# A change to a kernel

A Trainium2 kernel in raw Bass. Each change is traced through the code before it is run; then its result is given, and at the end why.

## The inputs

The reference program's inputs, by name, type and shape:

~~~text
x: float32 [12500, 32]
src: int32 [400000]
dst: int32 [400000]
edge_attr_4: float32 [400000, 4]
edge_attr_8: float32 [400000, 8]
L0_gnn_W1: float32 [8, 64]
L0_gnn_b1: float32 [64]
L0_gnn_W2: float32 [64, 64]
L0_gnn_b2: float32 [64]
L0_gnn_W3: float32 [64, 256]
L0_gnn_b3: float32 [256]
L0_gnn_Ws: float32 [8, 8]
L0_gnn_Wv: float32 [8, 8]
L1_gnn_attn_w: float32 [64]
~~~

## The kernel

This version passes the check below. Parts that the changes do not touch are left out, as marked.

~~~python
from contextlib import ExitStack
import concourse.bass as bass
from concourse import mybir
ALU = mybir.AluOpType
ACT = mybir.ActivationFunctionType
AX = mybir.AxisListType.X
F32 = mybir.dt.float32
I32 = mybir.dt.int32
P = 128
N, D = 12500, 32
E = 400000
T = E // P
MUL, NB, HR = 8, 8, 64
NTP = 4 * MUL * MUL
GT = 6
GC = GT * P
HC = GC // 2
SLOTS = 4
HALF = SLOTS // 2
ITERS = T // (GT * SLOTS)
CT = SLOTS * GT
PIECE = 8
LAST = ITERS * SLOTS
LAST_T = ITERS * CT
REST = T - LAST_T
# ... lines 26 to 28 left out
NJ = 98
NPAD = P * NJ
LASTJ = N - (P - 1) * NJ
FIRSTS = 800
ROW = E // FIRSTS
SEARCHES = 101
assert 0 < LASTJ <= NJ and NJ + 2 <= SEARCHES < ITERS and SEARCHES % 2 == 1
TW = D + 1
SW = D + 2
BT = 25
BLOCKS = T // BT
PAIRS = BLOCKS // 2
assert BLOCKS == 2 * PAIRS + 1
NBATCH = 7
BJ = NJ // NBATCH
SJ = 512 // D
PT = 2
GT1 = BT - PT
PC = PT * P
BC = BJ * TW
ROUND = 12582912.0
assert NBATCH * BJ == NJ and BC <= 512 and PT <= 3
TPAD = (ITERS + 1) * SLOTS * GT
# ... lines 52 to 57 stand in the diff
EPS = 1e-5
def build(nc, x, x_wide, x_t, src, src_pe, src_rows, dst, dst_firsts, dst_edges, sh, radial_t, w1, b1, w2, b2, w3, b3, w_self,
          attn, base, nodes, out):
    dst_v = dst.rearrange("(p t) -> p t", p=P)
    dst_rows = dst.rearrange("(r c) -> r c", c=ROW)
    scan0 = nc.dram_tensor("scan0", (E, D), F32, kind="Internal").ap()
    scan1 = nc.dram_tensor("scan1", (E, SW), F32, kind="Internal").ap()
    table = nc.dram_tensor("table", (NPAD, TW), F32, kind="Internal").ap()
    qrows = nc.dram_tensor("qrows", (BLOCKS + 2, PC), F32, kind="Internal").ap()
    starts = nc.dram_tensor("starts", (E, 1), F32, kind="Internal").ap()
    scan0_v = scan0.rearrange("(p t) d -> p t d", p=P)
# ... lines 69 to 76 stand in the diff
        def pb(name, shape):
            return ctx.enter_context(nc.psum_tensor(name, shape, F32))
        def sem(name):
            return ctx.enter_context(nc.semaphore(name))
        w1s = sb("w1s", [2 * NB, P])
        b1s = sb("b1s", [P, 1])
        w2s = sb("w2s", [P, P])
# ... lines 84 to 87 left out
        bases = sb("bases", [P, 1 + BJ + NBATCH + 1])
        iota = bases[:, 1:1 + BJ]
        near_bias = bases[:, 1 + BJ:1 + BJ + NBATCH]
        one = bases[:, 1 + BJ + NBATCH:]
        ident = sb("ident", [P, P])
        big = sb("big", [P, TPAD * 4])
        sh_v = big[:, :].rearrange("p (c k t) -> p c k t", k=4, t=CT)
        xts = big[0:D, 0:NPAD].rearrange("d (j p) -> d j p", j=NJ)
        pen = big[:, 0:T]
        fill = big[:, T:2 * T]
# ... lines 98 to 104 stand in the diff
        hid2 = early[:, SLOTS * HC:2 * SLOTS * HC].rearrange("p (b c) -> p b c", b=2)
        rows = early[:, 2 * SLOTS * HC:2 * SLOTS * HC + SLOTS * GT * XW].rearrange("p (k t c) -> p k t c", k=SLOTS, t=GT)
        near = [early[:, i * PC:(i + 1) * PC] for i in range(2)]
        qb = [early[:, (2 + i) * PC:(3 + i) * PC] for i in range(2)]
        hot = [early[:, 4 * PC + i * NBATCH * PC:4 * PC + (i + 1) * NBATCH * PC].rearrange("p (g e) -> p g e", g=NBATCH)
               for i in range(2)]
        hid1 = sb("hid1", [P, HC])
        hv = sb("hv", [P, 2, HALF * GT, 3 * MUL])
        bprod = sb("bprod", [P, HALF * GT, 3, MUL])
        PA = GT * MUL * 3 * MUL
        prod_f = sb("prod", [P, 2 * 2 * PA])
        prod_a = [prod_f[:, 2 * i * PA:(2 * i + 1) * PA] for i in range(2)]
        prod_b = [prod_f[:, (2 * i + 1) * PA:(2 * i + 2) * PA] for i in range(2)]
        red = sb("red", [P, NC, MUL, CT])
        tmp = sb("tmp", [P, 3, MUL, CT])
        msgs_f = sb("msgs", [P, 120 * D])
        sums_f = sb("sums", [P, 120 * D])
        keep8 = sb("keep8", [P, 2, PIECE * CT])
        def msgs(m, tiles):
# ... lines 124 to 136 stand in the diff
        junk = sb("junk", [P, FIRSTS])
        nodes_s = sb("nodes_s", [P, SEARCHES + 1])
        firsts_less = sb("firsts_less", [P, SEARCHES + 1])
        junk_row = sb("junk_row", [P, ROW])
        half_firsts = sb("half_firsts", [P, 1])
        row_i = sb("row_i", [P, 1], I32)
        dst_row = sb("dst_row", [P, ROW], I32)
        rows_all = [sb(f"rows_all{i}", [P, NJ + 1]) for i in range(2)]
        cnt_all = sb("cnt_all", [P, SEARCHES])
        upto = [sb(f"upto{i}", [P, NJ + 1]) for i in range(2)]
        end_f = sb("end_f", [P, NJ])
        end_i = sb("end_i", [P, NJ], I32)
        start_i = sb("start_i", [P, NJ], I32)
        deg = sb("deg", [P, NJ])
        has = sb("has", [P, NJ])
        has_w = sb("has_w", [P, NJ])
        firsts_r = sb("firsts_r", [TW, P], I32)
        lasts_r = sb("lasts_r", [TW, P], I32)
        cont_r = sb("cont_r", [TW, P])
        chain_r = sb("chain_r", [TW, P])
        contpen_r = sb("contpen_r", [TW, P])
        chainpen_r = sb("chainpen_r", [TW, P])
        fcount = sb("fcount", [P, 1])
        first_i = sb("first_i", [P, 1], I32)
        cr = [sb(f"cr{i}", [TW, P]) for i in range(6)]
        carry = sb("carry", [P, 2, TW])
        ends = sb("ends", [P, 2, TW])
        edge_row = sb("edge_row", [P, SW])
        edge_new = sb("edge_new", [P, SW])
        pm = sb("pm", [P, 4])
        agg0 = msgs_f[:, 0:NJ * D].rearrange("p (j w) -> p j w", j=NJ)
        agg1 = msgs_f[:, 0:NJ * SW].rearrange("p (j w) -> p j w", j=NJ)
# ... lines 169 to 175 stand in the diff
        score = sb("score", [P, 2, BT])
        diff = sb("diff", [P, 2, BT])
        got_f = [msgs_f[:, i * TW * BT:(i + 1) * TW * BT] for i in range(2)]
        got = [a.rearrange("p (f t) -> p f t", t=BT) for a in got_f]
        decay_f = msgs_f[:, 2 * TW * BT:3 * TW * BT]
        decay = decay_f.rearrange("p (f t) -> p f t", t=BT)
        enter1 = sb("enter1", [P, 1])
        run_at, run_size = 2 * BT * TW, 2 * (BT + 1) * SW
        run = prod_f[:, run_at:run_at + run_size].rearrange("p (k t w) -> p k t w", k=2, w=SW)
        picked_at = run_at + run_size
        picked = [prod_f[:, picked_at + i * BC:picked_at + (i + 1) * BC].rearrange("p (a w) -> p a w", a=BJ)
                  for i in range(2)]
        hid = pb("hid", [P, 2, 512])
        tpw = [pb(f"tpw{i}", [P, 3 * 512]) for i in range(2)]
        def tpw_v(b):
            return tpw[b][:, 0:GT * NTP].rearrange("p (t c) -> p t c", t=GT)
        acc_f = [tpw[i][:, 0:TW * BT] for i in range(2)]
        acc = [a.rearrange("p (f t) -> p f t", t=BT) for a in acc_f]
# ... lines 194 to 200 stand in the diff
        idx_in = [sem(f"idx_in{i}") for i in range(2)]
        rad_in = [sem(f"rad_in{i}") for i in range(2)]
        rows_in = [sem(f"rows_in{i}") for i in range(2)]
        layers_done, hid_ready = sem("layers_done"), sem("hid_ready")
        tpw_ready, tpw_used = sem("tpw_ready"), sem("tpw_used")
        hv_ready, bprod_ready, b_ready = sem("hv_ready"), sem("bprod_ready"), sem("b_ready")
        red_ready, scaled, msgs_ready = sem("red_ready"), sem("scaled"), sem("msgs_ready")
        sums_ready, sums_stored = sem("sums_ready"), [sem(f"sums_stored{i}") for i in range(2)]
        entered = sem("entered")
        keep_ready, keep8_ready, scanned = sem("keep_ready"), sem("keep8_ready"), sem("scanned")
        firsts_counted, row_ready, dst_row_in = sem("firsts_counted"), sem("row_ready"), sem("dst_row_in")
        row_counted = sem("row_counted")
        vec_step, masks_ready, nodes_ready = sem("vec_step"), sem("masks_ready"), sem("nodes_ready")
        to_pe, from_pe, to_act, from_act = sem("to_pe"), sem("from_pe"), sem("to_act"), sem("from_act")
        x_t_in, self_ready = sem("x_t_in"), sem("self_ready")
        edge_row_in, edge_row_out = sem("edge_row_in"), sem("edge_row_out")
        edge_new_ready = sem("edge_new_ready")
        batch_in = [[sem(f"batch{l}_in{i}") for i in range(NBATCH)] for l in range(2)]
        h1_ready, table_out, starts_out = sem("h1_ready"), sem("table_out"), sem("starts_out")
        fill_in, out_ready, out_stored = sem("fill_in"), sem("out_ready"), sem("out_stored")
        idx1_in = [sem(f"idx1_in{i}") for i in range(2)]
        ring_in = [sem(f"ring_in{i}") for i in range(2)]
        ring_used, block_step, exp_ready, row0_ready = sem("ring_used"), sem("block_step"), sem("exp_ready"), sem("row0_ready")
        pe_edges_in, qrows_ready, qrows_out = sem("pe_edges_in"), sem("qrows_ready"), sem("qrows_out")
        qb_in = [sem(f"qb_in{i}") for i in range(2)]
        near_ready, hot_ready = sem("near_ready"), sem("hot_ready")
        found_ready, found_used = sem("found_ready"), sem("found_used")
        mask_ready, picked_ready = sem("mask_ready"), sem("picked_ready")
        run_ready, run_stored = sem("run_ready"), [sem(f"run_stored{i}") for i in range(2)]
        decay_ready = sem("decay_ready")
        added, scanned1 = sem("added"), sem("scanned1")
        block = ctx.enter_context(nc.Block())
        @block.sync
        def _(sp):
# ... lines 235 to 242 stand in the diff
                sp.dma_start(b1s[units, :], b1).then_inc(weights_in, 16)
                sp.dma_start(b2s[units, :], b2).then_inc(weights_in, 16)
            sp.wait_ge(blocks_cleared, 2)
            for half in range(2):
# ... lines 247 to 270 stand in the diff
                    at = it * (SLOTS * HC) + (SLOTS + h * HALF) * HC
                    sp.wait_ge(rows_in[h], it * (16 * GT * HALF) + 16 * GT * HALF)
                    sp.dma_start(idx[:, h * HALF:(h + 1) * HALF, :],
                                 src[:, bass.ds(nxt, HALF * GT)]).then_inc(idx_in[h], 16)
                    sp.wait_ge(layers_done, it * SLOTS + (h + 1) * HALF)
                    sp.dma_start(rad[:, h * HALF:(h + 1) * HALF, :],
                                 radial_t[:, bass.ds(at, HALF * HC)]).then_inc(rad_in[h], 16)
            def store_sums(it, m):
                sp.wait_ge(sums_ready, it + 1)
                sp.dma_start(scan0_v[:, bass.ds(it * CT, CT), :], sums[m]).then_inc(sums_stored[m], 16)
            sp.wait_ge(qrows_ready, 1)
            sp.dma_start(qrows, row_q).then_inc(qrows_out, 16)
# ... lines 283 to 293 left out
            sp.dma_start(scan0_v[:, LAST_T:T, :], sums[0][:, 0:REST, :]).then_inc(sums_stored[0], 16)
            for h in range(2):
                sp.wait_ge(rad_in[h], 16 * (ITERS + 1))
            sp.wait_ge(qrows_out, 16)
            for b in range(NBATCH):
                sp.wait_ge(h1_ready, b + 1)
                if b == 0:
                    for k in range(2):
                        sp.dma_start(qb[k], qrows[k:k + 1, :].to_broadcast([P, PC])).then_inc(qb_in[k], 16)
                sp.dma_start(table_v[:, b * BJ:(b + 1) * BJ, :],
                             h1[0:P, b * BJ:(b + 1) * BJ, :]).then_inc(table_out, 16)
            sp.wait_ge(starts_out, 16 * NJ)
            sp.wait_ge(self_ready, -(-NJ // SJ))
            sp.dma_start(fill, starts_v).then_inc(fill_in, 16)
            def next_block(b, pair, k):
                sp.wait_ge(near_ready, b * NBATCH + NBATCH)
                sp.dma_start(qb[k], qrows[bass.ds(b + 2, 1), :].to_broadcast([P, PC])).then_inc(qb_in[k], 16)
                sp.wait_ge(ring_in[k], pair * (16 * GT1) + 16 * GT1)
                sp.dma_start(idx1[:, k, :], src[:, bass.ds(b * BT + 2 * BT, BT)]).then_inc(idx1_in[k], 16)
            def store_block(b, k):
                sp.wait_ge(run_ready, b + 1)
                sp.dma_start(scan1_v[:, bass.ds(b * BT, BT), :], run[:, k, 1:BT + 1, :])\
                  .then_inc(run_stored[k], 16)
            with sp.Fori(0, PAIRS) as pair:
                for k in range(2):
                    next_block(pair * 2 + k, pair, k)
                    store_block(pair * 2 + k, k)
# ... lines 321 to 332 stand in the diff
            for k in range(2):
                sp.wait_ge(qb_in[k], 16 * (PAIRS + 1))
        @block.gpsimd
        def _(pool):
            def gather(dest, source, index):
                return pool.indirect_dma_start(out=dest, out_offset=None, in_=source,
# ... lines 339 to 356 left out
            def gather_block(b, pair, k):
                pool.wait_ge(ring_used, b + 1)
                pool.wait_ge(found_ready, b * PT + 2 * PT)
                pool.wait_ge(idx1_in[k], pair * 16 + 16)
                pool.nop(nofuse=True)
                for t in range(GT1):
                    gather(ring[:, k, t, :], table[:, :], idx1[:, k, t:t + 1]).then_inc(ring_in[k], 16)
# ... lines 364 to 368 left out
            def gather_nodes(agg, scan, layer):
                for j in range(NJ):
                    gather(agg[:, j, :], scan[:, :], end_i[:, j:j + 1])\
                        .then_inc(batch_in[layer][j // BJ], 16)
# ... lines 373 to 387 left out
            pool.affine_select(out=ident[:, :], in_=ident[:, :], compare_op=ALU.not_equal, fill=1.0,
                               base=0, pattern=[[-1, P]], channel_multiplier=1).then_inc(ident_ready, 1)
# ... lines 390 to 396 left out
            for j in range(NJ):
                if j % BJ == 0:
                    pool.wait_ge(h1_ready, j // BJ + 1)
# ... lines 400 to 404 left out
            gather_block(BLOCKS - 1, PAIRS, 0)
# ... lines 406 to 410 left out
        def _(pe):
# ... lines 412 to 416 left out
                pe.wait_ge(hid_ready, g + 1)
                pe.matmul(hid[:, 1, 0:HC], w2s[:, :], hid1[:, :], start=True, stop=True)
                layer1((it + 1) if k == SLOTS - 1 else it, (k + 1) % SLOTS)
            def layer3(g, b):
                pe.wait_ge(tpw_used, g + 1)
                for t in range(GT):
# ... lines 423 to 433 stand in the diff
                    layer3(g, k % 2)
                    layers(g + 2, it + 1 if k + 2 >= SLOTS else it, (k + 2) % SLOTS)
            layer3(LAST, 0)
            turns = [0]
            def turn(out_ap, in_ap, size):
                turns[0] += 1
# ... lines 440 to 445 left out
            pe.wait_ge(x_in, 16 * 3)
            pe.wait_ge(tpw_used, LAST + 3)
            for j in range(NJ):
# ... lines 449 to 452 left out
                if at == SJ - 1 or j == NJ - 1:
                    mm.then_inc(self_ready, 1)
            def find_rows(b, k):
                pe.wait_ge(hot_ready, b * NBATCH + NBATCH + 2)
                for i in range(PT):
                    pe.wait_ge(found_used, b * PT + i + 1)
                    for g in range(NBATCH):
                        mm = pe.matmul(found[i][:, 0:BC], hot[k][:, g, i * P:(i + 1) * P],
                                       h1[:, g * BJ:(g + 1) * BJ, :].rearrange("p j w -> p (j w)"),
# ... lines 462 to 465 left out
            turn(hid[0:1, 1, 0:P], filled[:, T - 1:T], P)
# ... lines 467 to 470 left out
            turn(hid[0:TW, 1, 0:P], ends[:, 0, :], P)
            turn(hid[0:TW, 1, P:2 * P], ends[:, 1, :], P)
            turn(hid[:, 1, 0:TW], cr[5][:, :], TW)
            turn(hid[:, 1, P:P + TW], cr[4][:, :], TW)
        @block.scalar
        def _(act):
# ... lines 477 to 490 left out
            def count_firsts(it):
                act.activation(junk[:, :], firsts[:, :], ACT.Sign, bias=nodes_s[:, bass.ds(it + 1, 1)], scale=-1.0,
                               accum_out=firsts_less[:, bass.ds(it + 1, 1)]).then_inc(firsts_counted, 1)
            def choose_row(it):
                act.wait_ge(firsts_counted, it + 1)
                act.nop(nofuse=True)
                act.activation(row_i[:, :], firsts_less[:, bass.ds(it, 1)], ACT.Relu, bias=half_firsts[:, :],
                               scale=0.5).then_inc(row_ready, 1)
            def count_row(it):
                act.wait_ge(dst_row_in, it * 16 + 16)
                act.nop(nofuse=True)
# ... lines 502 to 515 stand in the diff
                               ACT.Copy).then_inc(keep8_ready, 1)
            def collect(it, m, before, tiles):
                act.wait_ge(scanned, it + 2)
                act.wait_ge(sums_stored[m], before * 16 + 16)
                act.activation(sums[m][:, 0:tiles, :], msgs(m, tiles).rearrange("p d t -> p t d"), ACT.Copy)\
                   .then_inc(sums_ready, 1)
            def iteration(it, m, before, searching, ahead=HALF):
                for k in range(SLOTS):
                    g = it * SLOTS + k
                    hidden(g + 2, k % 2)
                    if k % HALF == HALF - 1:
# ... lines 527 to 544 stand in the diff
                iteration(pair * 2 + 2, 0, pair, True)
            with act.Fori(SEARCHES // 2, ITERS // 2 - 1) as pair:
                iteration(pair * 2 + 1, 1, pair, False)
                iteration(pair * 2 + 2, 0, pair, False)
            iteration(ITERS - 1, 1, ITERS // 2 - 1, False, 1)
            collect(ITERS - 1, 1, ITERS // 2 - 1, CT)
            spread_keep(ITERS, 0, REST)
# ... lines 552 to 559 left out
            def exponents(b, k):
# ... lines 561 to 563 left out
                act.activation(decay[:, :, 1:], diff[:, 0, 1:].unsqueeze(1).to_broadcast([P, TW, BT - 1]), ACT.Exp)\
                   .then_inc(decay_ready, 1)
            def rows_out(b, k):
                act.wait_ge(scanned1, b + 1)
                act.activation(run[:, k, 1:, 0:TW], got[k].rearrange("p f t -> p t f"), ACT.Copy)\
                   .then_inc(run_ready, 1)
            def one_hot(b, pair, k):
                act.wait_ge(qb_in[k], pair * 16 + 16)
                act.wait_ge(found_ready, b * PT + PT)
# ... lines 573 to 590 left out
            exponents(BLOCKS - 1, 0)
            rows_out(BLOCKS - 1, 0)
# ... lines 593 to 598 left out
        def _(dve):
            done = [0]
            def link(ins):
                done[0] += 1
                ins.then_inc(vec_step, 1)
                dve.wait_ge(vec_step, done[0])
            asked = {"pe": 0, "act": 0}
            def turned(n=1):
                asked["pe"] += n
                dve.wait_ge(from_pe, asked["pe"])
            def applied(n=1):
                asked["act"] += n
                dve.wait_ge(from_act, asked["act"])
# ... lines 612 to 622 stand in the diff
                dve.sem_inc(sums_stored[m], 16)
            dve.sem_inc(ring_used, 2)
            dve.sem_inc(found_used, PT)
            dve.sem_inc(found_ready, 2 * PT)
            dve.sem_inc(hot_ready, 2)
            for k in range(2):
                dve.sem_inc(run_stored[k], 16)
            def slot(integers, quotient, temporary):
                link(dve.tensor_copy(quotient, integers))
                link(dve.tensor_scalar(temporary, quotient, 1.0 / BJ, -(BJ - 1) / (2.0 * BJ), ALU.mult, ALU.add))
                link(dve.tensor_scalar(temporary, temporary, ROUND, None, ALU.add))
                return dve.tensor_scalar(temporary, temporary, -ROUND, None, ALU.add)
# ... lines 635 to 653 stand in the diff
                dve.wait_ge(hv_ready, n + 1)
                dve.tensor_tensor(
                    bprod[:, 0:tiles, :, :], hv[:, h, 0:tiles, :].rearrange("p t (i u) -> p t i u", i=3),
                    sh1.rearrange("p o i t -> p (o t) i").unsqueeze(3).to_broadcast([P, tiles, 3, MUL]),
                    ALU.mult).then_inc(bprod_ready, 1)
            def bsum_end(n, h, count=HALF):
                slots, tiles = slice(h * HALF, h * HALF + count), count * GT
# ... lines 661 to 664 left out
            def products(g, k, b, n):
# ... lines 666 to 669 left out
                dve.tensor_tensor(
                    prod_a[b].rearrange("p (t w u) -> p t w u", t=GT, w=MUL),
                    w[:, :, 0:3 * MUL * MUL].rearrange("p t (w u) -> p t w u", w=MUL),
                    rows[:, k, :, 0:3 * MUL].unsqueeze(2).to_broadcast([P, GT, MUL, 3 * MUL]), ALU.mult)
                tiles = slice(k % HALF * GT, (k % HALF + 1) * GT)
                dve.tensor_tensor(
                    prod_b[b].rearrange("p (t i w u) -> p t i w u", t=GT, i=3, w=MUL),
                    w[:, :, 3 * MUL * MUL:].rearrange("p t (w u) -> p t w u", w=MUL).unsqueeze(2)
                    .to_broadcast([P, GT, 3, MUL, MUL]),
                    hv[:, k // HALF, tiles, :].rearrange("p t (i u) -> p t i u", i=3).unsqueeze(3)
                    .to_broadcast([P, GT, 3, MUL, MUL]),
# ... lines 681 to 688 left out
            def messages(it, m, tiles):
                sh_c = sh_v[:, bass.ds(it, 1), :, 0:tiles].rearrange("p o k t -> p (o k) t")
                sh0 = sh_c[:, 0:1, :].to_broadcast([P, MUL, tiles])
                dve.wait_ge(red_ready, it + 1)
                for i in range(3):
                    dve.tensor_tensor(tmp[:, i, :, 0:tiles], red[:, 1, :, 0:tiles],
                                      sh_c[:, 1 + i:2 + i, :].to_broadcast([P, MUL, tiles]), ALU.mult)
# ... lines 696 to 704 left out
            def carry_in(it, m, tiles):
# ... lines 706 to 708 left out
                dve.scalar_tensor_tensor(out=first, in0=msgs(1 - m, CT)[:, :, CT - 1],
                                         scalar=enter[:, bass.ds(it, 1)], in1=first,
                                         op0=ALU.mult, op1=ALU.add).then_inc(entered, 1)
            def scan(it, m, part, tiles):
                piece = msgs_f[:, m * CT * D + part * PIECE * tiles:m * CT * D + (part + 1) * PIECE * tiles]
                if part == 0:
                    dve.wait_ge(entered, it + 1)
                    dve.wait_ge(keep8_ready, it + 1)
                ins = dve.tensor_tensor_scan(piece, keep8[:, m, 0:PIECE * tiles], piece, 0.0, ALU.mult, ALU.add)
                if (part + 1) * PIECE == D:
                    ins.then_inc(scanned, 1)
            def groups(it, m, behind, ahead=HALF):
                for k in range(SLOTS):
# ... lines 722 to 727 stand in the diff
                        carry_in(behind, 1 - m, CT)
                    red_k = reduce(g, k)
                    if k % HALF == HALF - 1:
                        bsum_end(it * 2 + h + 1, 1 - h, ahead if h else HALF)
                    if behind is not None:
                        scan(behind, 1 - m, k, CT)
                    if k == SLOTS - 1:
# ... lines 735 to 744 stand in the diff
            groups(ITERS - 1, 1, ITERS - 2, 1)
            products(LAST, 0, 0, 2 * ITERS)
            carry_in(ITERS - 1, 1, CT)
            for part in range(D // PIECE):
                scan(ITERS - 1, 1, part, CT)
            reduce(LAST, 0).then_inc(red_ready, 1)
            dve.wait_ge(sums_ready, ITERS - 1)
# ... lines 752 to 758 left out
            link(dve.tensor_copy(keep[:, 0:T:CT], enter[:, :]))
            dve.sem_inc(to_pe, 1)
            link(dve.memset(cont_r[:, 0:1], 0.0))
            link(dve.tensor_tensor(cont_r[:, 1:P], firsts_r[:, 1:P], lasts_r[:, 0:P - 1], ALU.is_equal))
            link(dve.tensor_tensor(chain_r[:, :], firsts_r[:, :], lasts_r[:, :], ALU.is_equal))
# ... lines 764 to 766 left out
            link(dve.tensor_scalar(msgs_f[:, 0:T], dstf[:, :], dstf[:, 0:1], 0.0, ALU.is_equal, ALU.add,
                                   accum_out=fcount[:, :]))
            dve.scalar_tensor_tensor(out=first_i[:, :], in0=fcount[:, :], scalar=-1.0, in1=bases[:, 0:1],
                                     op0=ALU.add, op1=ALU.add).then_inc(masks_ready, 1)
            def carry_sums(width):
# ... lines 772 to 775 left out
                link(dve.memset(cr[2][0:width, 0:1], 0.0))
                link(dve.tensor_tensor(cr[2][0:width, 1:P], cr[1][0:width, 0:P - 1],
                                       cont_r[0:width, 1:P], ALU.mult))
                dve.sem_inc(to_pe, 1)
                turned()
            carry_sums(D)
            dve.wait_ge(edge_row_in, 16)
# ... lines 783 to 788 stand in the diff
            link(dve.tensor_scalar(rows_all[1][:, :], rows_all[0][:, :], 0.0, None, ALU.max))
            link(dve.scalar_tensor_tensor(out=upto[1][:, :], in0=rows_all[1][:, :], scalar=float(ROW),
                                          in1=upto[0][:, :], op0=ALU.mult, op1=ALU.add))
            link(dve.tensor_scalar(end_i[:, :], upto[1][:, 1:], -1.0, 0.0, ALU.add, ALU.max))
            dve.sem_inc(nodes_ready, 1)
            link(dve.tensor_tensor(deg[:, :], upto[1][:, 1:], upto[1][:, 0:NJ], ALU.subtract))
            link(dve.tensor_scalar(has[:, :], deg[:, :], 1.0, None, ALU.min))
            link(dve.tensor_scalar(has_w[:, :], has[:, :], 1.0 / 16.0, None, ALU.mult))
            link(dve.tensor_scalar(end_f[:, :], has[:, :], -float(ABSENT), float(ABSENT), ALU.mult, ALU.add))
            link(dve.tensor_tensor(start_i[:, :], upto[1][:, 0:NJ], end_f[:, :], ALU.add))
            link(dve.memset(tval[:, :], 0.0))
            dve.wait_ge(x_in, 16 * 3)
            for n in range(-(-NJ // SJ)):
                dve.wait_ge(self_ready, n + 1)
                cols = min(SJ, NJ - n * SJ)
                bank_ap = hid[:, 0, :] if n == 6 else bank(n)
                part = xs[:, n * SJ:n * SJ + cols, :]
                last = dve.scalar_tensor_tensor(out=part, in0=bank_ap[:, 0:cols * D].rearrange("p (j d) -> p j d", d=D),
# ... lines 807 to 809 left out
            link(dve.tensor_scalar(pen, keep[:, :], BIG, -BIG, ALU.mult, ALU.add))
            def bc(a):
                return a.unsqueeze(2).to_broadcast([P, BJ, D])
            vv = [a[0:P, :, :] for a in v]
            qq = [a[0:P, :] for a in q]
            def layernorm(dest):
                link(dve.tensor_reduce(qq[0], vv[1], AX, ALU.add))
                link(dve.tensor_scalar(qq[1], qq[0], 1.0 / D, None, ALU.mult))
                link(dve.tensor_tensor(vv[0], vv[1], bc(qq[1]), ALU.subtract))
                link(dve.tensor_tensor(vv[2], vv[0], vv[0], ALU.mult))
                link(dve.tensor_reduce(qq[0], vv[2], AX, ALU.add))
                link(dve.tensor_scalar(qq[2], qq[0], 1.0 / D, EPS, ALU.mult, ALU.add))
                dve.sem_inc(to_act, 1)
                applied()
                link(dve.reciprocal(qq[4], qq[3]))
                return dve.tensor_tensor(dest, vv[0], bc(qq[4]), ALU.mult)
            for b in range(NBATCH):
                js = slice(b * BJ, (b + 1) * BJ)
                dve.wait_ge(batch_in[0][b], 16 * BJ)
                link(dve.tensor_tensor(vv[0], agg0[0:P, js, :], bc(has_w[0:P, js]), ALU.mult))
                link(dve.tensor_tensor(vv[1], vv[0], xs[0:P, js, :], ALU.add))
                link(layernorm(h1[0:P, js, 0:D]))
                for a, dest in ((0, h1[0:P, js, D:TW].rearrange("p j o -> p (j o)")), (1, tval[0:P, js])):
                    link(dve.tensor_tensor(
                        vv[2], h1[0:P, js, 0:D],
                        attns[0:P, a * D:(a + 1) * D].unsqueeze(1).to_broadcast([P, BJ, D]), ALU.mult))
                    link(dve.tensor_reduce(dest, vv[2], AX, ALU.add))
                dve.sem_inc(h1_ready, 1)
            dve.wait_ge(fill_in, 16)
            link(dve.tensor_tensor_scan(filled, keep[:, :], fill, 0.0, ALU.mult, ALU.add))
            dve.sem_inc(to_pe, 1)
            carry_sums(1)
            link(dve.tensor_copy(carry[:, 0, 0:1], hid[:, 1, 0:1]))
            link(dve.tensor_scalar(spare, dstf[:, :], dstf[:, 0:1], carry[:, 0, 0:1], ALU.is_equal, ALU.mult))
            link(dve.tensor_tensor(filled, filled, spare, ALU.add))
            link(dve.memset(msgs_f[:, 0:3 * TW * BT], 0.0))
            link(dve.memset(run[:, 0, 0, SW - 1:SW], -BIG))
            dve.sem_inc(row0_ready, 1)
            def pick(b, k):
                edges = bass.ds(b * PT, PT)
                dve.tensor_tensor(mask[:, k, :, :], amod[:, edges].unsqueeze(2).to_broadcast([P, PT, BJ]),
                                  iota.unsqueeze(1).to_broadcast([P, PT, BJ]), ALU.is_equal).then_inc(mask_ready, 1)
                dve.wait_ge(mask_ready, b + 1)
                def keep_one(i):
                    dve.wait_ge(found_ready, b * PT + 2 * PT + i + 1)
                    if i > 1:
                        dve.wait_ge(picked_ready, b * PT + i - 1)
                    dve.tensor_tensor(picked[i % 2], found[i][:, 0:BC].rearrange("p (a w) -> p a w", a=BJ),
                                      mask[:, k, i, :].unsqueeze(2).to_broadcast([P, BJ, TW]), ALU.mult).then_inc(found_used, 1)
                keep_one(0)
                for i in range(PT):
                    if i + 1 < PT:
                        keep_one(i + 1)
                    dve.wait_ge(found_used, b * PT + PT + i + 1)
                    dve.tensor_reduce(ring[:, k, GT1 + i, :], picked[i % 2].rearrange("p a w -> p w a"), AX, ALU.add).then_inc(picked_ready, 1)
            def softmax_block(b, pair, k):
                n = b * BLOCK_STEPS
                edges = bass.ds(b * BT, BT)
                top = run[:, k, :, SW - 1]
                dve.wait_ge(ring_in[k], pair * (16 * GT1) + 16 * GT1)
                dve.wait_ge(picked_ready, b * PT + PT)
# ... lines 871 to 882 left out
                dve.tensor_tensor(diff[:, 0, :], top[:, 0:BT], pen[:, edges], ALU.add)\
# ... lines 884 to 890 left out
                for f in range(0, D, MUL):
                    ins = dve.tensor_tensor(acc[k][:, f:f + MUL, :].rearrange("p f t -> p t f"),
                                            acc[k][:, D, :].unsqueeze(2).to_broadcast([P, BT, MUL]),
                                            ring[:, k, :, f:f + MUL], ALU.mult)
                ins.then_inc(ring_used, 1)
                dve.tensor_copy(run[:, 1 - k, 0, SW - 1:SW], run[:, k, BT, SW - 1:SW]).then_inc(row0_ready, 1)
# ... lines 897 to 899 left out
                dve.scalar_tensor_tensor(out=first, in0=got[1 - k][:, :, BT - 1], scalar=enter1[:, :], in1=first,
                                         op0=ALU.mult, op1=ALU.add).then_inc(added, 1)
                dve.wait_ge(added, b + 1)
                for f in range(0, TW, PART):
                    part = slice(f * BT, min(f + PART, TW) * BT)
# ... lines 905 to 911 left out
            pick(BLOCKS - 1, 0)
            softmax_block(BLOCKS - 1, PAIRS, 0)
            dve.wait_ge(row0_ready, BLOCKS + 1)
            dve.wait_ge(scanned1, BLOCKS)
            dve.wait_ge(run_ready, BLOCKS)
            dve.tensor_copy(ends[:, 0, :], got[0][:, :, BT - 1])
            link(dve.tensor_copy(ends[:, 1, :], run[:, 1, 0, SW - 1:SW].to_broadcast([P, TW])))
            dve.sem_inc(to_pe, 2)
            turned(2)
            val, mx, cum, old, new, tot = (a[:, :] for a in cr)
            link(dve.tensor_copy(mx, hid[0:TW, 1, P:2 * P]))
            link(dve.tensor_copy(val, hid[0:TW, 1, 0:P]))
# ... lines 924 to 928 left out
            dve.sem_inc(to_act, 2)
# ... lines 930 to 936 left out
            dve.sem_inc(to_pe, 2)
            turned(2)
            link(dve.tensor_copy(carry[:, 0, :], hid[:, 1, 0:TW]))
            link(dve.tensor_copy(carry[:, 1, :], hid[:, 1, P:P + TW]))
# ... lines 941 to 945 left out
            dve.sem_inc(to_act, 1)
            applied()
            link(dve.tensor_scalar(edge_new[:, 0:TW], edge_row[:, 0:TW], pm[:, 1:2], None, ALU.mult))
            dve.tensor_copy(edge_new[:, SW - 1:SW], pm[:, 0:1])
            dve.scalar_tensor_tensor(out=edge_new[:, 0:TW], in0=carry[:, 0, :], scalar=pm[:, 2:3],
                                     in1=edge_new[:, 0:TW], op0=ALU.mult, op1=ALU.add)\
               .then_inc(edge_new_ready, 1)
            for b in range(NBATCH):
                js = slice(b * BJ, (b + 1) * BJ)
                dve.wait_ge(batch_in[1][b], 16 * BJ)
                link(dve.reciprocal(qq[4], agg1[0:P, js, D:TW].rearrange("p j o -> p (j o)")))
# ... lines 957 to 963 stand in the diff
    import concourse.bacc as bacc
    from concourse.bass_utils import run_bass_kernel_spmd
    get = {k: np.asarray(a) for k, a in inputs.items()}
    def features(a):
        return np.concatenate([a[..., 0:MUL]] + [a[..., MUL + i::3] for i in range(3)], axis=-1)
    x, src, dst = features(get["x"]), get["src"], get["dst"]
    src_t = np.zeros((P, SPAD), src.dtype)
    src_t[:, 0:T] = src.reshape(P, T)
    radial = np.zeros((NB, TPAD, P), get["edge_attr_8"].dtype)
    radial[:, 0:T, :] = get["edge_attr_8"].reshape(P, T, NB).transpose(2, 1, 0)
    radial_t = radial.reshape(NB, TPAD // GT, GT // 2, 2, P).transpose(3, 0, 1, 2, 4)
    sh = np.zeros((P, TPAD, 4), get["edge_attr_4"].dtype)
    sh[:, 0:T, :] = get["edge_attr_4"].reshape(P, T, 4)
    x_wide = np.concatenate([np.zeros_like(x[:, 0:MUL]), x[:, 0:MUL], x], axis=1)
    edge_tiles = src.reshape(P, BLOCKS, BT)[:, :, GT1:]
    src_rows = np.zeros((BLOCKS + 2, PT, P), src.dtype)
    src_rows[0:BLOCKS] = edge_tiles.transpose(1, 2, 0)
    x_pad = np.zeros((NPAD, D), x.dtype)
    x_pad[0:N] = x
# ... lines 983 to 992 left out
    base = np.zeros((P, 1 + BJ + NBATCH + 1), np.float32)
    base[:, 0] = [p * T for p in range(P)]
    base[:, 1:1 + BJ] = range(BJ)
    base[:, 1 + BJ:1 + BJ + NBATCH] = [[-(p * NBATCH + g) for g in range(NBATCH)] for p in range(P)]
    base[:, -1] = 1.0
    nodes = np.array([[p * NJ - 0.5 + j for j in range(-1, SEARCHES)] for p in range(P)], np.float32)
    edges = dst.reshape(P, T)
    arrays = dict(
        x=x_pad, x_wide=x_wide, x_t=x_pad.reshape(P, NJ, D).transpose(2, 1, 0), src=src_t,
        src_pe=edge_tiles.reshape(P, BLOCKS * PT), src_rows=src_rows.reshape(BLOCKS + 2, PT * P), dst=dst,
        dst_firsts=dst.reshape(FIRSTS, ROW)[:, 0].reshape(1, FIRSTS),
        dst_edges=np.stack([edges[:, 0], edges[:, T - 1]]),
        sh=sh.reshape(P, TPAD // CT, CT, 4).transpose(0, 1, 3, 2).reshape(P, 4 * TPAD), radial_t=radial_t.reshape(2 * NB, TPAD // GT * HC),
# ... lines 1006 to 1008 left out
        attn=features(get["L1_gnn_attn_w"].reshape(2, D)).reshape(1, 2 * D), base=base, nodes=nodes)
# ... lines 1010 to 1013 left out
    args.append(nc.dram_tensor("out_nodes", (N, D), F32, kind="ExternalOutput").ap())
    build(nc, *args)
    r = run_bass_kernel_spmd(nc, [arrays], core_ids=[0])
    nodes = r.results[0]["out_nodes"]
    return np.concatenate([nodes[:, 0:MUL], nodes[:, MUL:].reshape(N, 3, MUL).transpose(0, 2, 1).reshape(N, 3 * MUL)],
                          axis=1)
~~~

## The check

Each version is built for the chip and then run in the instruction-level simulator with its race detector on. The run must end, and the outputs must be finite and agree with the reference within bounds. A version can fail by a data race, a semaphore race, a deadlock, NaN or inf, wrong values, a read of memory that it has not written, or a refusal by the build. The simulator fills memory that was never written with NaN and refuses most reads of bytes that still belong to an earlier tile.

## Change 1, to the kernel above

~~~diff
--- before.py
+++ after.py
@@ -52,6 +52,7 @@
 SPAD = max(TPAD, (BLOCKS + 1) * BT)
 assert NPAD <= 4 * TPAD
 ABSENT = 1 << 20
+OPENING = 8 * 4 * CT
 BLOCK_STEPS = 6
 PART = 6
 BIG = 1.0e30
@@ -69,8 +70,8 @@
     scan1_v = scan1.rearrange("(p t) d -> p t d", p=P)
     starts_v = starts.rearrange("(p t) o -> p (t o)", p=P)
     table_v = table.rearrange("(p j) w -> p j w", p=P)
-    out_v = out[0:(P - 1) * NJ, :].rearrange("(p j) d -> p j d", p=P - 1)
-    out_last = out[(P - 1) * NJ:N, :].rearrange("(p j) d -> p j d", p=1)
+    out_v = out[0:(P - 1) * NJ, :].rearrange("(p j) d -> p (j d)", p=P - 1)
+    out_last = out[(P - 1) * NJ:N, :].rearrange("(p j) d -> p (j d)", p=1)
     with ExitStack() as ctx:
         def sb(name, shape, dt=F32):
             return ctx.enter_context(nc.sbuf_tensor(name, shape, dt))
@@ -98,7 +99,8 @@
         filled = big[:, 2 * T:3 * T]
         dstf = sb("dstf", [P, T])
         keep = sb("keep", [P, T])
-        xs = sb("xs", [P, NJ, D])
+        xs_f = sb("xs", [P, NJ * D])
+        xs = xs_f[:, :].rearrange("p (j d) -> p j d", d=D)
         idx = sb("idx", [P, SLOTS, GT], I32)
         early = sb("early", [P, max(2 * SLOTS * HC + SLOTS * GT * XW, (4 + 2 * NBATCH) * PC)])
         rad = early[0:2 * NB, 0:SLOTS * HC].rearrange("p (k c) -> p k c", k=SLOTS)
@@ -124,13 +126,15 @@
             return msgs_f[:, m * CT * D:m * CT * D + tiles * D].rearrange("p (d t) -> p d t", t=tiles)
         sums = [sums_f[:, i * CT * D:(i + 1) * CT * D].rearrange("p (t d) -> p t d", d=D) for i in range(2)]
         state = sb("state", [P, D])
+        v_f = sb("v_f", [P, max(3 * BJ * D, 2 * BLOCKS * PT + 3 * PC)])
+        v = [v_f[:, i * BJ * D:(i + 1) * BJ * D].rearrange("p (j d) -> p j d", d=D) for i in range(3)]
         amod = sb("amod", [P, BLOCKS * PT])
-        rounded = prod_f[:, 0:BLOCKS * PT]
-        src_pe_i = prod_f[:, BLOCKS * PT:2 * BLOCKS * PT]
+        rounded = v_f[:, 0:BLOCKS * PT]
+        src_pe_i = v_f[:, BLOCKS * PT:2 * BLOCKS * PT]
         row_at = 2 * BLOCKS * PT
-        row_i32 = prod_f[0:BLOCKS + 2, row_at:row_at + PC]
-        row_q = prod_f[0:BLOCKS + 2, row_at + PC:row_at + 2 * PC]
-        rounded_row = prod_f[0:BLOCKS + 2, row_at + 2 * PC:row_at + 3 * PC]
+        row_i32 = v_f[0:BLOCKS + 2, row_at:row_at + PC]
+        row_q = v_f[0:BLOCKS + 2, row_at + PC:row_at + 2 * PC]
+        rounded_row = v_f[0:BLOCKS + 2, row_at + 2 * PC:row_at + 3 * PC]
         mask = sb("mask", [P, 2, PT, BJ])
         enter = sb("enter", [P, ITERS + 1])
         firsts = sb("firsts", [P, FIRSTS], I32)
@@ -169,7 +173,6 @@
         spare = msgs_f[:, 0:T]
         h1 = sums_f[:, 0:NJ * TW].rearrange("p (j w) -> p j w", j=NJ)
         tval = sb("tval", [P, NJ])
-        v = [sb(f"v{i}", [P, BJ, D]) for i in range(3)]
         q = [sb(f"q{i}", [P, BJ]) for i in range(6)]
         idx1 = sb("idx1", [P, 2, BT], I32)
         ring = prod_f[:, 0:2 * BT * TW].rearrange("p (k t w) -> p k t w", k=2, w=TW)
@@ -194,7 +197,9 @@
         def bank(i):
             return tpw[i // 3][:, (i % 3) * 512:(i % 3 + 1) * 512]
         found = [bank(2), bank(5), hid[:, 0, :]]
-        weights_in, w3_in, edges_in, x_in = sem("weights_in"), sem("w3_in"), sem("edges_in"), sem("x_in")
+        weights_in, w3_in, dst_in, x_in = sem("weights_in"), sem("w3_in"), sem("dst_in"), sem("x_in")
+        base_in, sh_in, sh_rest_in = sem("base_in"), sem("sh_in"), sem("sh_rest_in")
+        edges_in, firsts_in = sem("edges_in"), sem("firsts_in")
         cleared, w3_scaled, starts_zeroed = sem("cleared"), sem("w3_scaled"), sem("starts_zeroed")
         blocks_cleared = sem("blocks_cleared")
         ident_base, ident_ready = sem("ident_base"), sem("ident_ready")
@@ -235,8 +240,6 @@
             for h in range(2):
                 sp.dma_start(idx[:, h * HALF:(h + 1) * HALF, :],
                              src[:, h * HALF * GT:(h + 1) * HALF * GT]).then_inc(idx_in[h], 16)
-            for k in range(2):
-                sp.dma_start(idx1[:, k, :], src[:, k * BT:(k + 1) * BT]).then_inc(idx1_in[k], 16)
             sp.dma_start(rad[:, 0:HALF, :], radial_t[:, 0:HALF * HC]).then_inc(rad_in[0], 16)
             for half in range(2):
                 units = slice(half * HR, (half + 1) * HR)
@@ -247,24 +250,27 @@
                 units = slice(half * HR, (half + 1) * HR)
                 sp.dma_start(w1s[half * NB:(half + 1) * NB, units], w1).then_inc(weights_in, 16)
                 sp.dma_start(w2s[units, units], w2).then_inc(weights_in, 16)
-            sp.dma_start(bases[:, :], base).then_inc(weights_in, 16)
-            sp.dma_start(nodes_s[:, :], nodes).then_inc(weights_in, 16)
-            sp.dma_start(firsts[:, :], dst_firsts.to_broadcast([P, FIRSTS])).then_inc(weights_in, 16)
-            sp.dma_start(src_pe_i.bitcast(I32), src_pe).then_inc(pe_edges_in, 16)
-            sp.dma_start(row_i32.bitcast(I32), src_rows).then_inc(pe_edges_in, 16)
             sp.wait_ge(cleared, 1)
             sp.dma_start(w3s[0:HR, :], w3).then_inc(w3_in, 16)
             sp.dma_start(w3s[HR:HR + 1, :], b3).then_inc(w3_in, 16)
-            sp.wait_ge(cleared, 2)
-            sp.dma_start(big[:, :], sh).then_inc(edges_in, 16)
-            sp.dma_start(sums_f[:, 0:T].bitcast(I32), dst_v).then_inc(edges_in, 16)
             sp.dma_start(rad[:, HALF:SLOTS, :], radial_t[:, HALF * HC:SLOTS * HC]).then_inc(rad_in[1], 16)
+            sp.dma_start(big[:, 0:OPENING], sh[:, 0:OPENING]).then_inc(sh_in, 16)
+            sp.dma_start(src_pe_i.bitcast(I32), src_pe).then_inc(pe_edges_in, 16)
+            sp.dma_start(row_i32.bitcast(I32), src_rows).then_inc(pe_edges_in, 16)
+            sp.dma_start(sums_f[:, 0:T].bitcast(I32), dst_v).then_inc(dst_in, 16)
+            sp.dma_start(nodes_s[:, :], nodes).then_inc(base_in, 16)
+            sp.dma_start(bases[:, :], base).then_inc(base_in, 16)
+            sp.dma_start(firsts[:, :], dst_firsts.to_broadcast([P, FIRSTS])).then_inc(firsts_in, 16)
+            sp.dma_start(big[:, OPENING:], sh[:, OPENING:]).then_inc(sh_rest_in, 16)
+            sp.wait_ge(cleared, 3)
             sp.dma_start(starts_v, msgs_f[:, 0:T]).then_inc(starts_zeroed, 16)
             sp.dma_start(firsts_r[:, :], dst_edges[0:1, :].to_broadcast([TW, P])).then_inc(edges_in, 16)
             sp.dma_start(lasts_r[:, :], dst_edges[1:2, :].to_broadcast([TW, P])).then_inc(edges_in, 16)
             sp.dma_start(wselfs[:, :], w_self).then_inc(x_in, 16)
             sp.dma_start(attns[:, :], attn.to_broadcast([P, 2 * D])).then_inc(x_in, 16)
             sp.dma_start(xs[0:P, :, :], x.rearrange("(p j) d -> p j d", p=P)).then_inc(x_in, 16)
+            for k in range(2):
+                sp.dma_start(idx1[:, k, :], src[:, k * BT:(k + 1) * BT]).then_inc(idx1_in[k], 16)
             def refill(it):
                 for h in range(2):
                     nxt = it * (SLOTS * GT) + (SLOTS + h * HALF) * GT
@@ -321,12 +327,12 @@
             store_block(BLOCKS - 1, 0)
             for b in range(NBATCH):
                 sp.wait_ge(out_ready, b + 1)
-                sp.dma_start(out_v[:, b * BJ:(b + 1) * BJ, :],
-                             h1[0:P - 1, b * BJ:(b + 1) * BJ, 0:D]).then_inc(out_stored, 16)
+                sp.dma_start(out_v[:, b * BJ * D:(b + 1) * BJ * D],
+                             xs_f[0:P - 1, b * BJ * D:(b + 1) * BJ * D]).then_inc(out_stored, 16)
                 cols = min(BJ, LASTJ - b * BJ)
                 if cols > 0:
-                    sp.dma_start(out_last[:, b * BJ:b * BJ + cols, :],
-                                 h1[P - 1:P, b * BJ:b * BJ + cols, 0:D]).then_inc(out_stored, 16)
+                    sp.dma_start(out_last[:, b * BJ * D:(b * BJ + cols) * D],
+                                 xs_f[P - 1:P, b * BJ * D:(b * BJ + cols) * D]).then_inc(out_stored, 16)
             sp.wait_ge(out_stored, 16 * (NBATCH + -(-LASTJ // BJ)))
             sp.wait_ge(idx_in[1], 16 * (ITERS + 1))
             sp.wait_ge(idx1_in[1], 16 * (PAIRS + 1))
@@ -423,11 +429,11 @@
                     at = t % 2 * HC + t // 2 * P
                     mm = pe.matmul(tpw_v(b)[:, t, :], hid2[:, b, at:at + P], w3s[:, :], start=True, stop=True)
                 mm.then_inc(tpw_ready, 1)
-            pe.wait_ge(weights_in, 16 * 11)
-            pe.wait_ge(w3_scaled, 1)
+            pe.wait_ge(weights_in, 16 * 8)
             layer1(0, 0)
             layers(0, 0, 0)
             layers(1, 0, 1)
+            pe.wait_ge(w3_scaled, 1)
             with pe.Fori(0, ITERS) as it:
                 for k in range(SLOTS):
                     g = it * SLOTS + k
@@ -502,14 +508,14 @@
                 act.activation(junk_row[:, :], dst_row[:, :], ACT.Sign, bias=nodes_s[:, bass.ds(it, 1)], scale=-1.0,
                                accum_out=cnt_all[:, bass.ds(it, 1)]).then_inc(row_counted, 1)
             def search(it, k):
-                if k == 0:
+                if k == 1:
                     count_firsts(it)
                 if k == 2:
                     count_row(it)
                 if k == 3:
                     choose_row(it + 1)
-            act.wait_ge(weights_in, 16 * 11)
-            act.wait_ge(cleared, 3)
+            act.wait_ge(weights_in, 16 * 8)
+            act.wait_ge(cleared, 2)
             def spread_keep(it, m, tiles):
                 act.activation(keep8[:, m, 0:PIECE * tiles].rearrange("p (f t) -> p f t", t=tiles),
                                keep[:, bass.ds(it * CT, tiles)].unsqueeze(1).to_broadcast([P, PIECE, tiles]),
@@ -527,18 +533,23 @@
                         h = k // HALF
                         spread_hv(it * 2 + h + 1, it + 1 if h else it, 1 - h, ahead if h else HALF)
                     if k == 1:
+                        if before is None:
+                            act.wait_ge(keep_ready, 1)
                         spread_keep(it, m, CT)
                     if searching:
+                        if k == 1 and before is None:
+                            act.wait_ge(base_in, 16 * 2)
+                            act.wait_ge(firsts_in, 16)
+                            act.wait_ge(qrows_out, 16)
                         search(it, k)
                     if k == SLOTS - 1 and before is not None:
                         collect(it - 1, 1 - m, before, CT)
+            choose_row(0)
             act.wait_ge(layers_done, 1)
             silu1().then_inc(hid_ready, 1)
             hidden(0, 0)
             hidden(1, 1)
             spread_hv(0, 0, 0)
-            act.wait_ge(keep_ready, 1)
-            choose_row(0)
             iteration(0, 0, None, True)
             with act.Fori(0, SEARCHES // 2) as pair:
                 iteration(pair * 2 + 1, 1, pair, True)
@@ -612,11 +623,11 @@
             dve.memset(w1s[:, :], 0.0).then_inc(blocks_cleared, 1)
             dve.memset(w2s[:, :], 0.0).then_inc(blocks_cleared, 1)
             dve.memset(w3s[:, :], 0.0).then_inc(cleared, 1)
-            dve.memset(msgs_f[:, :], 0.0).then_inc(cleared, 1)
             link(dve.memset(hid2[:, :, :], 0.0))
             dve.memset(hid2[HR:HR + 1, :, :], 1.0)
             dve.memset(half_firsts[:, :], FIRSTS / 2.0 - 1.0)
             dve.memset(firsts_less[:, 0:1], 0.0).then_inc(cleared, 1)
+            dve.memset(msgs_f[:, :], 0.0).then_inc(cleared, 1)
             dve.sem_inc(firsts_counted, 1)
             dve.sem_inc(tpw_used, 2)
             for m in range(2):
@@ -635,19 +646,20 @@
             dve.wait_ge(w3_in, 32)
             w110 = w3s[:, 0:3 * MUL * MUL].rearrange("p (w u) -> p w u", w=MUL)[:, :, 0:MUL]
             dve.tensor_scalar(w110, w110, 1.0 / 3.0 ** 0.5, None, ALU.mult).then_inc(w3_scaled, 1)
-            dve.wait_ge(edges_in, 16 * 4)
-            link(dve.tensor_copy(dstf[:, :], sums_f[:, 0:T].bitcast(I32)))
-            dve.memset(keep[:, 0:1], 0.0)
-            link(dve.tensor_tensor(keep[:, 1:T], dstf[:, 1:T], dstf[:, 0:T - 1], ALU.is_equal))
-            link(dve.tensor_copy(enter[:, :], keep[:, 0:T:CT]))
-            link(dve.memset(keep[:, 0:T:CT], 0.0))
-            dve.sem_inc(keep_ready, 1)
-            dve.wait_ge(starts_zeroed, 16)
             dve.wait_ge(pe_edges_in, 32)
             link(slot(src_pe_i.bitcast(I32), amod[:, :], rounded[:, :]))
             link(dve.scalar_tensor_tensor(out=amod[:, :], in0=rounded[:, :], scalar=-float(BJ), in1=amod[:, :],
                                           op0=ALU.mult, op1=ALU.add))
             slot(row_i32.bitcast(I32), rounded_row, row_q).then_inc(qrows_ready, 1)
+            def find_starts():
+                dve.wait_ge(dst_in, 16)
+                link(dve.tensor_copy(dstf[:, :], sums_f[:, 0:T].bitcast(I32)))
+                dve.memset(keep[:, 0:1], 0.0)
+                link(dve.tensor_tensor(keep[:, 1:T], dstf[:, 1:T], dstf[:, 0:T - 1], ALU.is_equal))
+                link(dve.tensor_copy(enter[:, :], keep[:, 0:T:CT]))
+                link(dve.memset(keep[:, 0:T:CT], 0.0))
+                dve.sem_inc(keep_ready, 1)
+                dve.wait_ge(starts_zeroed, 16)
             def bsum(n, it, h, count=HALF):
                 tiles = count * GT
                 sh1 = sh_v[:, bass.ds(it, 1), 1:4, h * HALF * GT:h * HALF * GT + tiles]
@@ -722,6 +734,8 @@
                     g = it * SLOTS + k
                     h = k // HALF
                     products(g, k, k % 2, it * 2 + h)
+                    if k == 0 and behind is None:
+                        find_starts()
                     if k % HALF == HALF - 1:
                         bsum(it * 2 + h + 1, it + 1 if h else it, 1 - h, ahead if h else HALF)
                     if k == 0 and behind is not None:
@@ -735,10 +749,12 @@
                         red_k.then_inc(red_ready, 1)
                         messages(it, m, CT)
             dve.sem_inc(scanned, 1)
+            dve.wait_ge(sh_in, 16)
             bsum(0, 0, 0)
             bsum_end(0, 0)
-            dve.wait_ge(qrows_out, 16)
             groups(0, 0, None)
+            dve.wait_ge(sh_rest_in, 16)
+            dve.wait_ge(edges_in, 16 * 2)
             with dve.Fori(0, ITERS // 2 - 1) as pair:
                 groups(pair * 2 + 1, 1, pair * 2)
                 groups(pair * 2 + 2, 0, pair * 2 + 1)
@@ -783,6 +799,7 @@
             dve.tensor_tensor(edge_new[:, 0:D], edge_row[:, 0:D], hid[:, 1, 0:D], ALU.add)\
                .then_inc(edge_new_ready, 1)
             dve.wait_ge(row_counted, SEARCHES)
+            dve.wait_ge(base_in, 16 * 2)
             link(dve.tensor_scalar(upto[0][:, :], cnt_all[:, 1:NJ + 2], 0.5, ROW / 2.0, ALU.mult, ALU.add))
             link(dve.tensor_scalar(rows_all[0][:, :], firsts_less[:, 1:NJ + 2], 0.5, FIRSTS / 2.0 - 1.0,
                                    ALU.mult, ALU.add))
@@ -957,7 +974,7 @@
                 link(dve.tensor_tensor(qq[5], qq[4], has[0:P, js], ALU.mult))
                 link(dve.tensor_tensor(vv[0], agg1[0:P, js, 0:D], bc(qq[5]), ALU.mult))
                 link(dve.tensor_tensor(vv[1], vv[0], h1[0:P, js, 0:D], ALU.add))
-                layernorm(h1[0:P, js, 0:D]).then_inc(out_ready, 1)
+                layernorm(xs[0:P, js, :]).then_inc(out_ready, 1)
                 dve.wait_ge(out_ready, b + 1)
 def kernel(**inputs):
     import numpy as np
~~~

### Trace

1. Hunks in order.
   - `OPENING = 8 * 4 * CT` is added.
   - `out_v` and `out_last` become `p (j d)` views.
   - `xs_f` is added, with `xs` a view of it.
   - `v_f` holds `v` and the index scratch, which leaves `prod_f`. The three old `v{i}` tensors go.
   - New semaphores are `dst_in`, `base_in`, `sh_in`, `sh_rest_in` and `firsts_in`.
   - SP: opening loads are reordered, `sh` is split, and the `idx1` loads come later.
   - SP: results leave from `xs_f`.
   - PE: `weights_in` 8, with the `w3_scaled` wait after `layers(1, 0, 1)`.
   - ACT: `count_firsts` at k=1, `cleared` 2, new waits in iteration 0, and an earlier `choose_row(0)`.
   - DVE: the `msgs_f` memset comes last, `find_starts` runs inside `groups(0, 0, None)`, and the waits move.
   - DVE: a `base_in` wait is added, and the final layernorm goes to `xs`.

2. Numbers: T=3125, CT=24, ITERS=130, TPAD=3144, BLOCKS=125, PC=256, BJ=14, LASTJ=54, OPENING=768.

3. `weights_in`: `b1s` and `b2s` over two halves give 4 DMAs, and `w1s` and `w2s` give 4 more. The total is 8 DMAs, 128 counts. The old 11 was these plus bases, nodes and firsts. PE and ACT wait for exactly the full sum.

4. `cleared`: increment 1 is `w3s`, 2 is `firsts_less[:, 0:1]`, 3 is `msgs_f`. Does ACT at 2 know that `hid2` and `half_firsts` are set? Both memsets precede the `firsts_less` memset on DVE, and the Trainium skill (PSUM page) calls the VectorE queue strict FIFO with updates fired at completion. The `hid2` zero memset is also linked. SP waits for 3 before `starts_v <- msgs_f[:, 0:T]`, so the zeros are in place.

5. Who next overwrites `msgs_f` while that DMA reads it? `messages(0, ...)` runs at k=3 of `groups(0, 0, None)`. `find_starts` runs at k=0 and ends with `dve.wait_ge(starts_zeroed, 16)`. That line closes it.

6. Scratch in `v_f`: size is max(3\*448=1344, 500+768=1268) = 1344 columns, the same as the three old tensors together. The last slice ends at 1268 and has 127 partitions. The aliases are `v[0]` 0:448, `v[1]` 448:896 and `v[2]` 896:1344. `row_q` is 756:1012, shared by `v[1]` and `v[2]`.
   DVE no longer waits for `qrows_out` before the groups. Can the layernorm write `v_f` while SP still stores `row_q`? ACT executes `act.wait_ge(qrows_out, 16)` in iteration 0 at k=1. ACT then produces `sums_ready`, and DVE waits for `sums_ready` ITERS-1 before the node stage. The store is therefore ordered before the first write of `vv[0]`. `products` writes `prod_f`, which has no scratch left in it.

7. `sh`: DVE waits for `sh_in` before `bsum(0, 0, 0)`. In `groups(0, 0, None)`, `bsum` reads iteration 0 and, at k=3, iteration 1, which is columns 96 to 191. `messages(0)` reads 0 to 95. All are below 768. The loop's `groups(1)` reads iteration 2 onwards, and `sh_rest_in` is awaited before it. The last `groups(129)` reads iteration 130, columns 12480 to 12575, inside 12576.

8. `dst`: the DMA writes `sums_f[:, 0:T]` and `find_starts` waits for `dst_in` 16. Could ACT `collect` overwrite it first? `collect(0)` runs in iteration 1 at k=3 and waits for `scanned` 2, which comes from `scan(0)` on DVE after `find_starts`. The old `edges_in` of 4 becomes 2 (`firsts_r`, `lasts_r`), awaited before the loop and well before the `cont_r` reads.

9. `link` inside `find_starts`: `done[0]` is a Python count, and `groups(0, 0, None)` is outside any `Fori`, so the steps stay absolute and in trace order. The `behind is None` branch emits nothing in the looped calls.

10. Deadlock: ACT now waits for `keep_ready` in iteration 0 at k=1. DVE reaches `find_starts` after `products(0, ...)`.
    - That needs `tpw` group 0, thus PE `layer3(0)`, thus `hidden(0, 0)`, which ACT issued before the iteration.
    - PE `w3_scaled` needs `w3_in` 32, which SP issues after `cleared` 1.
    - `layers(1, 0, 1)` prepares slot 2 from `rad_in[1]`, and that load also sits before the `cleared` 3 wait on SP.
    - `pe_edges_in` loads are before it too. SP waits for `qrows_ready` only after all opening loads are issued, and DVE signals it without needing ACT.
    - ACT's `qrows_out` wait then follows from SP. No cycle appears in the printed lines.

11. `choose_row(0)` waits for `firsts_counted` 1, whose only earlier increment is DVE's `sem_inc`, as `count_firsts(0)` follows it on ACT. Its operands are `firsts_less[:, 0]` = 0 and `half_firsts` = 399, covered by step 4. Row 399 is in range.
    At k=1 `count_firsts(0)` raises the count to 2, and at k=3 `choose_row(1)` waits for 2. In the middle, it=50 waits for 52 after 51 counts plus 1. In the last, it=100 waits for 102 after 101 plus 1. `row_i` is rewritten at k=3 only after `count_row` at k=2 awaited `dst_row_in`, so the gather has read it.

12. `nodes_s` and `firsts`: first reads are `count_firsts(0)` at k=1 and `count_row(0)` at k=2, both behind `base_in` 32 and `firsts_in` 16. DVE reads `bases[:, 0:1]` for `first_i` before its own printed `base_in` wait. Is that unordered? ACT took `base_in` in iteration 0, and DVE already waited for `sums_ready` ITERS-1 from later ACT instructions. The order holds through ACT. The later readers `iota` and `near_bias` come after still more waits.

13. Moved `idx1` loads: the tensor is its own, the first read is in the pool's block gathers behind `idx1_in[k]`, and SP issues both before the refill at blocks 2 and 3. The `rad` upper half is not memset by anyone, as `hid2` starts at SLOTS\*HC.

14. Output: `layernorm(xs[0:P, js, :])` reads `vv[0]`, which derives from `agg1` and `h1`. The layer 0 reads of `xs` are long finished on the same engine through links, so no residual is lost. SP waits for `out_ready` b+1 and stores columns b\*448 to (b+1)\*448, which is j\*32+d in both views. For partition 127 the counts are 14, 14, 14, 12, then -2, which is 4 stores. `-(-54 // 14)` is 4, so the final wait for 11 DMAs matches.

15. The new views keep row contiguity, and DMAs touch SBUF and DRAM only. Five added semaphores leave the total far below 256, the number on the core, of which some are reserved. SBUF use does not grow.

16. Left-out pool lines, the left-out lines of `products` and the interior of `layer1` cannot be checked. The printed lines leave no fault. The riskiest new access is the node-stage write of `v_f` over `row_q`, which `act.wait_ge(qrows_out, 16)` followed by DVE's `sums_ready` wait closes. The forecast is a pass.

Verdict before the run: it passes the check (chance of passing: 88 in 100).

### Result

The version passed the check. It also gave the right result on a Trainium2 chip.

## Why change 1 passed

A near version failed with a semaphore race:

~~~text
SemaphoreRace: DVE (I-2702) waits for semaphore $102 dst_in >= 16, which can be met by SP (I-71) (incremented it to 16) and also by SP (I-79) (incremented it to 48): on hardware the wait may pass after either.
~~~

From that version to this one:

~~~diff
--- before.py
+++ after.py
@@ -199,5 +199,6 @@
         found = [bank(2), bank(5), hid[:, 0, :]]
         weights_in, w3_in, dst_in, x_in = sem("weights_in"), sem("w3_in"), sem("dst_in"), sem("x_in")
-        base_in, sh_in, firsts_in = sem("base_in"), sem("sh_in"), sem("firsts_in")
+        base_in, sh_in, sh_rest_in = sem("base_in"), sem("sh_in"), sem("sh_rest_in")
+        edges_in, firsts_in = sem("edges_in"), sem("firsts_in")
         cleared, w3_scaled, starts_zeroed = sem("cleared"), sem("w3_scaled"), sem("starts_zeroed")
         blocks_cleared = sem("blocks_cleared")
@@ -261,9 +262,9 @@
             sp.dma_start(bases[:, :], base).then_inc(base_in, 16)
             sp.dma_start(firsts[:, :], dst_firsts.to_broadcast([P, FIRSTS])).then_inc(firsts_in, 16)
-            sp.dma_start(big[:, OPENING:], sh[:, OPENING:]).then_inc(sh_in, 16)
+            sp.dma_start(big[:, OPENING:], sh[:, OPENING:]).then_inc(sh_rest_in, 16)
             sp.wait_ge(cleared, 3)
             sp.dma_start(starts_v, msgs_f[:, 0:T]).then_inc(starts_zeroed, 16)
-            sp.dma_start(firsts_r[:, :], dst_edges[0:1, :].to_broadcast([TW, P])).then_inc(dst_in, 16)
-            sp.dma_start(lasts_r[:, :], dst_edges[1:2, :].to_broadcast([TW, P])).then_inc(dst_in, 16)
+            sp.dma_start(firsts_r[:, :], dst_edges[0:1, :].to_broadcast([TW, P])).then_inc(edges_in, 16)
+            sp.dma_start(lasts_r[:, :], dst_edges[1:2, :].to_broadcast([TW, P])).then_inc(edges_in, 16)
             sp.dma_start(wselfs[:, :], w_self).then_inc(x_in, 16)
             sp.dma_start(attns[:, :], attn.to_broadcast([P, 2 * D])).then_inc(x_in, 16)
@@ -753,6 +754,6 @@
             bsum_end(0, 0)
             groups(0, 0, None)
-            dve.wait_ge(sh_in, 32)
-            dve.wait_ge(dst_in, 16 * 3)
+            dve.wait_ge(sh_rest_in, 16)
+            dve.wait_ge(edges_in, 16 * 2)
             with dve.Fori(0, ITERS // 2 - 1) as pair:
                 groups(pair * 2 + 1, 1, pair * 2)
~~~

The easiest place to break was the early waits on loads that are still in flight together. DVE takes `dve.wait_ge(dst_in, 16)` in `find_starts` and `dve.wait_ge(sh_in, 16)` before `bsum(0, 0, 0)`, while SP may already have issued later loads. This version gives `dst_in` one DMA, the `sums_f` load, and `sh_in` one, the opening 768 columns. So 16 can only mean that load. The later loads count on `sh_rest_in` and `edges_in`, each awaited at its full sum, 16 and 32.

In the near version `firsts_r` and `lasts_r` also incremented `dst_in`. The message says the wait for 16 can be met by I-71 (to 16) and by I-79 (to 48). 48 is three DMAs, so I-71 is likely the `sums_f` load and I-79 likely the `lasts_r` load. `sh_in` had the same shape there, a first wait at 16 with two loads on it; the message does not name it.

The rule comes from the message, and the Trainium skill's DMA page supports it: two DMAs in flight on one semaphore can fill the count before the first has landed, and HWDGE posts 16 − k at once. Whether the near version reads stale bytes on a chip was not run.

The trace in hindsight. The forecast was right. One detail is false: step 7 says the loop's `groups(1)` reads iteration 2 onwards, but its `bsum` at k=1 and its `messages` read iteration 1, columns 96 to 191. Those columns lie in the opening load, so the step's conclusion stands. The deciding waits are in steps 7 and 8: they match `sh_in` 16, `dst_in` 16, `sh_rest_in` 16 and `edges_in` 32 to the right loads. Neither asks whether another DMA could fill the 16, so the real risk was passed over, though the facts that close it are set down. The `qrows_out` path of step 6 and the ordering through ACT of step 12 hold in the printed code, and the clean run agrees. Recounted and correct: 8 weight DMAs, scratch end 1268 of 1344, `firsts_counted` 52 and 102, and 11 output stores. Step 10's absence of a cycle rested partly on left-out pool lines; the result settles that doubt. Step 15 gave "far below 256" without a total.

To carry over. When a change splits startup loads so that one is awaited earlier, list every DMA that increments each awaited semaphore. A wait for 16 that is meant for one load is safe only if every other DMA that increments the semaphore is ordered after the wait or after that load's increment.
